# A change to a kernel

A Trainium2 kernel in Tile for eight cores. Each change is traced through the code before it is run; then its result is given, and at the end why.

## The inputs

From the reference program:

~~~python
kernel_name = 'mk_rec_standalone_d1_rec_r8_39ea29'
_drawn_inputs = setup_float32
def setup_float32(seed: int=0):
    np.random.seed(seed)
    _w = jnp.asarray
    def _rec_inputs():
        import jax
        import jax.numpy as jnp
        _rk = jax.random.key(0)
        r_features = jax.random.uniform(jax.random.fold_in(_rk, 1), (512, 2, 5128), jnp.float32, 0.0, 1)
        r_stm = 0.00782532 + 1.00527 * jax.random.normal(jax.random.fold_in(_rk, 2), (512, 2, 1), jnp.float32)
        return (r_features, r_stm)
    r_features, r_stm = _rec_inputs()
    def _L0_rec_setup():
        import jax, jax.numpy as jnp
        import numpy as np
        B, P, NUM_FEATURES, M = (512, 2, 5128, 512)
        key = jax.random.key(0)
        ks = jax.random.split(key, 8)
        return {'features': jax.random.uniform(ks[0], (B, P, NUM_FEATURES), dtype=jnp.float32), 'stm': jax.random.normal(ks[1], (B, P, 1), dtype=jnp.float32), 'W_ft': jax.random.normal(ks[2], (M, NUM_FEATURES), dtype=jnp.float32) * 0.01, 'b_ft': jax.random.normal(ks[3], (M,), dtype=jnp.float32) * 0.01, 'W1': jax.random.normal(ks[4], (32, 2 * M), dtype=jnp.float32) * 0.05, 'b1': jax.random.normal(ks[5], (32,), dtype=jnp.float32) * 0.05, 'W2': jax.random.normal(ks[6], (1, 32), dtype=jnp.float32) * 0.1, 'b2': jax.random.normal(ks[7], (1,), dtype=jnp.float32) * 0.1}
    _L0_rec_all = _L0_rec_setup()
    _L0_rec_in = {k: v for k, v in _L0_rec_all.items() if k in ('W_ft', 'b_ft', 'W1', 'b1', 'W2', 'b2')}
    del _L0_rec_all
    return {'r_features': r_features, 'r_stm': r_stm, 'L0_rec_W_ft': _L0_rec_in['W_ft'], 'L0_rec_b_ft': _L0_rec_in['b_ft'], 'L0_rec_W1': _L0_rec_in['W1'], 'L0_rec_b1': _L0_rec_in['b1'], 'L0_rec_W2': _L0_rec_in['W2'], 'L0_rec_b2': _L0_rec_in['b2']}
def setup_float32(seed=0):
    import zlib
    import numpy as np
    out = dict(_drawn_inputs(seed))
    spreads = {}
    factors = {'L0_rec_b_ft': 2.8}
    for name, (base, spread) in spreads.items():
        noise = np.random.default_rng([zlib.crc32(name.encode()), seed]).standard_normal(out[name].shape)
        drawn = base * np.exp(spread * noise) if base else spread * noise
        out[name] = jnp.asarray(drawn.astype(out[name].dtype))
    for name, factor in factors.items():
        out[name] = (out[name] * factor).astype(out[name].dtype)
    return out
def setup_inputs():
    return {k: jnp.asarray(v).astype(jnp.bfloat16) for k, v in setup_float32(0).items()}
~~~

## The kernel

This version passes the check below.

~~~python
from concourse import bass, mybir
from concourse.libnrt import (
    PhysicalAddress,
    get_dma_mask_from_physical,
    logical_to_physical_core_id,
)
from concourse.masks import make_identity
CHIP = 8
NODE = 128
AX = ("core_a", "core_b", "hbm")
KT = 5
FS = 641
PAIRS = [("A", 4), ("B", 6), ("C", 2)]
STEP = {2 * _j + _s: (_n, _q, _s) for _j, (_n, _q) in enumerate(PAIRS) for _s in range(2)}
STEP[6] = ("s", 1, 0)
def input_shard_spec():
    return {
        "L0_rec_W_ft": (None, AX),
        "r_stm": (AX, None, None),
    }
def _mask(src, dst, n):
    free = get_dma_mask_from_physical(src, dst)
    eng = [e for e in range(16) if free >> e & 1][:n]
    return sum(1 << e for e in eng), len(eng)
def kernel(tc, ins, outs):
    nc = tc.nc
    bf = mybir.dt.bfloat16
    f32 = mybir.dt.float32
    A = mybir.AluOpType
    ET = mybir.EngineType
    RELU = mybir.ActivationFunctionType.Relu
    COPY = mybir.ActivationFunctionType.Copy
    X, W = ins["r_features"], ins["L0_rec_W_ft"]
    Xr = X[:, :, :].rearrange("b p f -> (b p) f")
    out = outs[0]
    with (
        tc.sbuf_pool(name="s", bufs=1) as pool,
        tc.psum_pool(name="ring", bufs=4) as ring,
        tc.psum_pool(name="pone", bufs=1) as pone,
    ):
        wn = pool.tile([128, 4, FS], bf, name="wn")
        xn = [pool.tile([128, 640], bf, name=f"xn{s}") for s in range(2)]
        xp = {n: pool.tile([128, 8, 160], bf, name=f"xp{n}") for n in "BC"}
        xb = pool.tile([128, 4, 160], bf, name="xb")
        xo = pool.tile([128, 640], bf, name="xo")
        wt = pool.tile([128, KT, 512], bf, name="wt")
        xtc = pool.tile([128, KT, 256], bf, name="xtc")
        xt = {i: pool.tile([128, KT, 128], bf, name=f"xt{i}") for i in (0, 1, 2, 3, 6, 7)}
        xt |= {4 + s: xtc[:, :, 128 * s : 128 * s + 128] for s in range(2)}
        part = [pool.tile([128, 512], bf, name=f"part{s}") for s in range(6)]
        part += [pool.tile([128, 256], bf, name=f"part6{h}") for h in range(2)]
        recv = {f"{n}{j}": pool.tile([128, 512], bf, name=f"recv{n}{j}") for n, _ in PAIRS for j in range(2)}
        recv |= {f"s{h}": pool.tile([128, 256], bf, name=f"recvs{h}") for h in range(2)}
        slots = list(recv)
        sums = {n: pool.tile([128, 512], bf, name=f"sum{n}") for n in ("A", "B", "AB", "AC", "all")}
        ident = pool.tile([128, 128], bf, name="ident")
        diag = pool.tile([128, 128], bf, name="diag")
        junk = pool.tile([128, 512], bf, name="junk")
        xlt = pool.tile([9, 128], bf, name="xlt")
        stm_b = pool.tile([9, 128], bf, name="stm_b")
        xl9 = pool.tile([9, 128], bf, name="xl9")
        wl9 = pool.tile([9, 512], bf, name="wl9")
        wlr = pool.tile([1, 512], bf, name="wlr")
        stm_c = pool.tile([128, 1], bf, name="stm_c")
        stm_f = pool.tile([128, 1], f32, name="stm_f")
        w1n = pool.tile([128, 8, 32], bf, name="w1n")
        w1t = pool.tile([128, 8, 32], bf, name="w1t")
        b1r = pool.tile([1, 32], bf, name="b1r")
        b2r = pool.tile([1, 1], bf, name="b2r")
        w2c = pool.tile([32, 1], bf, name="w2c")
        ones = pool.tile([1, 64], bf, name="ones")
        warm = pool.tile([1, 64], bf, name="warm")
        l1 = [pool.tile([128, 128], bf, name=f"l1{h}") for h in range(4)]
        l2 = pool.tile([32, 64], bf, name="l2")
        res = pool.tile([1, 64], bf, name="res")
        clip = pool.tile([128, 128], f32, name="clip")
        one_c = pool.tile([128, 1], f32, name="one_c")
        gat = pool.tile([1, 8, 64], bf, name="gat")
        bank = [pone.tile([128, 512], f32, name=f"bank{h}") for h in range(4)]
        red = [t[:, 0:128] for t in bank]
        with (
            tc.manual_schedule(engines={ET.PE, ET.DVE, ET.Activation, ET.SP, ET.Pool}),
            tc.collective(
                replica_groups=[list(range(8))],
                shared_outs=[r[:] for r in recv.values()] + [gat[:], wl9[0:8, :]],
                sems=7,
            ) as cc,
        ):
            nc.vector.memset(xlt[:], 1.0)
            make_identity(nc, ident[:])
            def xor(p, s):
                return (p | s) - (p & s)
            def load_w(mb, eng):
                eng.dma_start(out=wn[:, mb, :], in_=W[128 * mb : 128 * mb + 128, :])
            load_w(0, nc.scalar)
            load_w(1, nc.scalar)
            pid = nc.sync.partition_id()
            f0 = pid * FS
            pair = ((pid + 4) & 6) * 128
            def load_a(s):
                nc.sync.dma_start(out=xn[s][:], in_=Xr[bass.ds(pair + 128 * s, 128), bass.ds(f0, 640)])
            load_a(0)
            load_w(2, nc.sync)
            load_w(3, nc.sync)
            load_a(1)
            def quarters(dst, row, n):
                for i in range(4):
                    nc.sync.dma_start(
                        out=dst[32 * i : 32 * i + 32],
                        in_=Xr[bass.ds(row, n), bass.ds(f0 + 160 * i, 160)].rearrange("(j b) c -> b j c", b=32),
                    )
            for n, q in PAIRS[1:]:
                quarters(xp[n], xor(pid & 6, q) * 128, 256)
            quarters(xb, xor(pid, 1) * 128, 128)
            nc.sync.dma_start(out=xo[:], in_=Xr[bass.ds(pid * 128, 128), bass.ds(f0, 640)])
            stm = ins["r_stm"][:, :, :].rearrange("b p o -> (b p o)")
            nc.gpsimd.dma_start(out=wlr[:], in_=W[:, 640:641].rearrange("m o -> o m"))
            nc.gpsimd.dma_start(out=stm_c[:], in_=stm.unsqueeze(1))
            nc.gpsimd.dma_start(out=stm_b[:], in_=stm.unsqueeze(0).to_broadcast([9, 128]))
            w1v = ins["L0_rec_W1"][:, :].rearrange("n (c i a) -> i n c a", i=4, a=32)
            for i in range(4):
                nc.sync.dma_start(out=w1n[32 * i : 32 * i + 32], in_=w1v[i])
            nc.sync.dma_start(
                out=xlt[0:8, :], in_=Xr[bass.ds(pid * 128, 128), 640 : 8 * FS : FS].rearrange("n r -> r n")
            )
            nc.sync.dma_start(out=wl9[8:9, :], in_=ins["L0_rec_b_ft"][:].unsqueeze(0))
            nc.sync.dma_start(out=b1r[:], in_=ins["L0_rec_b1"][:].unsqueeze(0))
            nc.sync.dma_start(out=b2r[:], in_=ins["L0_rec_b2"][:].unsqueeze(0))
            nc.sync.dma_start(out=w2c[:], in_=ins["L0_rec_W2"][:, :].rearrange("o k -> k o"))
            nc.vector.memset(junk[:], 0.0)
            nc.vector.memset(ones[:], 1.0)
            nc.vector.memset(one_c[:], 1.0)
            nc.vector.memset(gat[:], 0.0)
            nc.scalar.copy(warm[:], ones[:])
            idle = ring.tile([128, 512], f32, name="acc")
            for w in (512, 512, 512, 512, 256):
                nc.tensor.matmul(idle[:, 0:w], lhsT=junk[:, 0:128], rhs=junk[:, 0:w], start=True, stop=True)
            def transposes(src, dst, spec):
                v = src[:, 0:640].rearrange("p (c k) -> p k c", k=KT)
                for t, ks, copy in spec:
                    t = t[:].bitcast(bf)[:, 0 : 128 * len(ks)].rearrange("p (k c) -> p k c", c=128)
                    for k in ks:
                        nc.tensor.transpose(t[:, k - ks[0], :], v[:, k], ident[:])
                    copy(dst[:, ks[0] : ks[-1] + 1, :], t)
            def wcols(mb):
                return wt[:, :, 128 * mb : 128 * mb + 128]
            def dve_xpose(dst, src):
                v = src.rearrange("p j (a k) -> p k j a", k=KT)
                for k in range(KT):
                    nc.vector.transpose(dst[:, k, :], v[:, k])
            def acc():
                return ring.tile([128, 512], f32, name="acc")
            def mm(a, i, lo=0, hi=512):
                for k in range(KT):
                    nc.tensor.matmul(a, lhsT=xt[i][:, k, :], rhs=wt[:, k, lo:hi], start=k == 0, stop=k == KT - 1)
            def into_red(src, lo, dg, mb, last=False):
                nc.tensor.matmul(
                    red[mb], lhsT=src[:, lo : lo + 128], rhs=dg, start=False, stop=last, skip_group_check=True
                )
            sem = {n: cc.sems[{"A": 0, "B": 6, "C": 1 + (n == "C1")}.get(n[0], 3 + (n == "s1"))] for n in slots}
            cnt = {}
            def send(steps):
                for arm in tc.SwitchCoreId([ET.Pool], n=2 * NODE):
                    par = arm.node_id_4 & 1
                    rank = arm.logical % CHIP
                    base = arm.logical % NODE - rank
                    src = arm.pa.phys % NODE
                    for i in steps:
                        n, q, s = STEP[min(i, 6)]
                        if n == "s":
                            to, slot = rank ^ 1, f"s{i - 6}"
                        else:
                            to, slot = ((rank & 6) ^ q) + s, f"{n}{rank & 1}"
                        dst = logical_to_physical_core_id(base + to, par, trn_type="TRN2")
                        pa = PhysicalAddress.from_phys(dst)
                        mask, cnt[slot] = _mask(src, dst, 8 if q & 4 else 16)
                        cc.remote_dma(
                            recv[slot][:], part[i][:], remote_sem=sem[slot],
                            pid=pa.pnc, routing_id=pa.rid, dma_engine_mask=mask,
                        )
            def arrived(*names):
                cc.wait_inc(sem[names[0]], sum(cnt[n] for n in names), acquire=[recv[n][:] for n in names])
            def add(dst, x, y):
                nc.vector.tensor_tensor(dst[:], x[:], y[:], op=A.add)
            vcopy, scopy = nc.vector.tensor_copy, nc.scalar.copy
            lo, hi, full = range(0, 2), range(2, 5), range(0, 5)
            transposes(wn[:, 0, :], wcols(0), [(bank[0], full, vcopy)])
            transposes(wn[:, 1, :], wcols(1), [(bank[1], full, scopy)])
            transposes(xn[0], xt[0], [(bank[3], lo, scopy), (bank[2], hi, vcopy)])
            transposes(wn[:, 2, :], wcols(2), [(bank[0], full, vcopy)])
            transposes(wn[:, 3, :], wcols(3), [(bank[1], lo, scopy), (bank[3], hi, vcopy)])
            a = acc()
            mm(a[:, 0:256], 0, 0, 256)
            transposes(xn[1], xt[1], [(bank[2], lo, scopy), (bank[0], hi, vcopy)])
            mm(a[:, 256:512], 0, 256, 512)
            nc.scalar.copy(part[0][:], a[:])
            cc.remote_dma_broadcast_einops(
                wl9[0:8, :], wlr[:], remote_sem=cc.sems[0], repeat="R p f -> S (R p) f"
            )
            nc.scalar.copy(stm_f[:], stm_c[:])
            nc.scalar.activation(diag[:], ident[:], COPY, scale=stm_f[:, 0:1])
            for i in (2, 3):
                dve_xpose(xt[i], xp["B"][:, 4 * i - 8 : 4 * i - 4, :])
            dve_xpose(xtc, xp["C"][:])
            for i in range(1, 4):
                a = acc()
                mm(a[:], i)
                nc.scalar.copy(part[i][:], a[:])
            dve_xpose(xt[6], xb[:])
            for i in range(4, 6):
                a = acc()
                mm(a[:], i)
                nc.scalar.copy(part[i][:], a[:])
            v = xo[:].rearrange("p (c k) -> p k c", k=KT)
            for k in range(KT):
                t = bank[k // 4][:, 128 * (k % 4) : 128 * (k % 4) + 128]
                nc.tensor.matmul(t, lhsT=v[:, k], rhs=diag[:], start=True, stop=True)
            scopy(xt[7][:, 0:4, :], bank[0][:].rearrange("p (k c) -> p k c", c=128))
            scopy(xt[7][:, 4, :], bank[1][:, 0:128])
            for h in range(2):
                a = acc()
                mm(a[:, 0:256], 6, 256 * h, 256 * h + 256)
                nc.scalar.copy(part[6 + h][:], a[:, 0:256])
            send(range(8))
            first = ("A0", "A1")
            cc.wait_inc(
                sem["A0"], 16 + sum(cnt[n] for n in first), acquire=[recv[n][:] for n in first] + [wl9[0:8, :]]
            )
            arrived("B0", "B1")
            for n in ("C0", "C1", "s0", "s1"):
                arrived(n)
            add(sums["A"], recv["A0"], recv["A1"])
            add(sums["B"], recv["B0"], recv["B1"])
            add(sums["AB"], sums["A"], sums["B"])
            nc.vector.tensor_tensor(xl9[:], xlt[:], stm_b[:], op=A.mult)
            nc.vector.transpose(w1t[:].rearrange("p c n -> p (c n)"), w1n[:].rearrange("p c n -> p (c n)"))
            for mb in range(4):
                for k in range(KT):
                    nc.tensor.matmul(
                        red[mb], lhsT=wt[:, k, 128 * mb : 128 * mb + 128],
                        rhs=xt[7][:, k, :],
                        start=k == 0, stop=False, skip_group_check=True,
                    )
            add(sums["AC"], sums["AB"], recv["C0"])
            add(sums["all"], sums["AC"], recv["C1"])
            for mb in range(4):
                into_red(wl9, 128 * mb, xl9[:], mb)
            ps2 = acc()[0:32, 0:64]
            ps3 = acc()[0:1, 0:64]
            for mb in range(4):
                into_red(recv[f"s{mb // 2}"], 128 * (mb % 2), diag[:], mb)
            for mb in range(4):
                into_red(sums["all"], 128 * mb, diag[:], mb, True)
                if mb == 1:
                    nc.scalar.activation(clip[:], red[mb], RELU, bias=one_c[:], scale=-1.0)
                    nc.scalar.activation(l1[mb][:], clip[:], RELU, bias=one_c[:], scale=-1.0)
                else:
                    nc.vector.tensor_scalar(l1[mb][:], red[mb], 0.0, 1.0, op0=A.max, op1=A.min)
            nc.tensor.matmul(ps2, lhsT=b1r[:], rhs=ones[:], start=True, stop=False)
            nc.tensor.matmul(ps3, lhsT=b2r[:], rhs=ones[:], start=True, stop=False)
            for mb in range(4):
                for p in range(2):
                    nc.tensor.matmul(
                        ps2, lhsT=w1t[:, 4 * p + mb, :], rhs=l1[mb][:, p::2],
                        start=False, stop=(mb == 3 and p == 1),
                    )
            nc.vector.tensor_scalar(l2[:], ps2, 0.0, 1.0, op0=A.max, op1=A.min)
            nc.tensor.matmul(ps3, lhsT=w2c[:], rhs=l2[:], start=False, stop=True)
            nc.vector.tensor_copy(res[:], ps3)
            for arm in tc.SwitchCoreId([ET.Pool], n=2 * NODE):
                par = arm.node_id_4 & 1
                rank = arm.logical % CHIP
                base = arm.logical % NODE - rank
                dst = logical_to_physical_core_id(base, par, trn_type="TRN2")
                pa = PhysicalAddress.from_phys(dst)
                mask, n = _mask(arm.pa.phys % NODE, dst, 16)
                mask &= -mask
                cc.remote_dma(
                    gat[:, rank, :], res[:], remote_sem=cc.sems[5],
                    pid=pa.pnc, routing_id=pa.rid, dma_engine_mask=mask,
                )
            for arm in tc.SwitchCoreId([ET.Pool], n=2 * NODE):
                if arm.logical % CHIP == 0:
                    cc.wait_inc(cc.sems[5], 8, acquire=[gat[:]])
        nc.sync.dma_start(out=out[:, :].rearrange("(x n) o -> x (n o)", x=1), in_=gat[:].rearrange("p r n -> p (r n)"))
~~~

## The check

Each version is built for the chip and then run in the instruction-level simulator with its race detector on. The run must end, and the outputs must be finite and agree with the reference within bounds. A version can fail by a data race, a semaphore race, a deadlock, NaN or inf, wrong values, a read of memory that it has not written, or a refusal by the build. The simulator fills memory that was never written with NaN and refuses most reads of bytes that still belong to an earlier tile. Tile gives a tile its slot at its first write; tiles of one tag take their slots in the order in which the code first writes them, while other ready work may be reordered; a deadlock over slots is found when the kernel is built.

## Change 1, to the kernel above

~~~diff
--- before.py
+++ after.py
@@ -58,8 +58,8 @@
         junk = pool.tile([128, 512], bf, name="junk")
         xlt = pool.tile([9, 128], bf, name="xlt")
         stm_b = pool.tile([9, 128], bf, name="stm_b")
-        xl9 = pool.tile([9, 128], bf, name="xl9")
-        wl9 = pool.tile([9, 512], bf, name="wl9")
+        xl9 = pool.tile([128, 128], bf, name="xl9")
+        wl9 = pool.tile([128, 512], bf, name="wl9")
         wlr = pool.tile([1, 512], bf, name="wlr")
         stm_c = pool.tile([128, 1], bf, name="stm_c")
         stm_f = pool.tile([128, 1], f32, name="stm_f")
@@ -87,21 +87,26 @@
             ) as cc,
         ):
             nc.vector.memset(xlt[:], 1.0)
+            nc.vector.memset(wl9[:], 0.0)
+            nc.vector.memset(xl9[:], 0.0)
             make_identity(nc, ident[:])
             def xor(p, s):
                 return (p | s) - (p & s)
             def load_w(mb, eng):
                 eng.dma_start(out=wn[:, mb, :], in_=W[128 * mb : 128 * mb + 128, :])
-            load_w(0, nc.scalar)
-            load_w(1, nc.scalar)
+            load_w(0, nc.sync)
+            load_w(1, nc.sync)
             pid = nc.sync.partition_id()
             f0 = pid * FS
-            pair = ((pid + 4) & 6) * 128
+            pid2 = nc.scalar.partition_id()
+            pair = ((pid2 + 4) & 6) * 128
             def load_a(s):
-                nc.sync.dma_start(out=xn[s][:], in_=Xr[bass.ds(pair + 128 * s, 128), bass.ds(f0, 640)])
+                nc.scalar.dma_start(
+                    out=xn[s][:], in_=Xr[bass.ds(pair + 128 * s, 128), bass.ds(pid2 * FS, 640)]
+                )
             load_a(0)
-            load_w(2, nc.sync)
-            load_w(3, nc.sync)
+            load_w(2, nc.scalar)
+            load_w(3, nc.scalar)
             load_a(1)
             def quarters(dst, row, n):
                 for i in range(4):
@@ -117,12 +122,12 @@
             nc.gpsimd.dma_start(out=wlr[:], in_=W[:, 640:641].rearrange("m o -> o m"))
             nc.gpsimd.dma_start(out=stm_c[:], in_=stm.unsqueeze(1))
             nc.gpsimd.dma_start(out=stm_b[:], in_=stm.unsqueeze(0).to_broadcast([9, 128]))
+            nc.sync.dma_start(
+                out=xlt[0:8, :], in_=Xr[bass.ds(pid * 128, 128), 640 : 8 * FS : FS].rearrange("n r -> r n")
+            )
             w1v = ins["L0_rec_W1"][:, :].rearrange("n (c i a) -> i n c a", i=4, a=32)
             for i in range(4):
                 nc.sync.dma_start(out=w1n[32 * i : 32 * i + 32], in_=w1v[i])
-            nc.sync.dma_start(
-                out=xlt[0:8, :], in_=Xr[bass.ds(pid * 128, 128), 640 : 8 * FS : FS].rearrange("n r -> r n")
-            )
             nc.sync.dma_start(out=wl9[8:9, :], in_=ins["L0_rec_b_ft"][:].unsqueeze(0))
             nc.sync.dma_start(out=b1r[:], in_=ins["L0_rec_b1"][:].unsqueeze(0))
             nc.sync.dma_start(out=b2r[:], in_=ins["L0_rec_b2"][:].unsqueeze(0))
@@ -232,7 +237,7 @@
             add(sums["A"], recv["A0"], recv["A1"])
             add(sums["B"], recv["B0"], recv["B1"])
             add(sums["AB"], sums["A"], sums["B"])
-            nc.vector.tensor_tensor(xl9[:], xlt[:], stm_b[:], op=A.mult)
+            nc.vector.tensor_tensor(xl9[0:9, :], xlt[:], stm_b[:], op=A.mult)
             nc.vector.transpose(w1t[:].rearrange("p c n -> p (c n)"), w1n[:].rearrange("p c n -> p (c n)"))
             for mb in range(4):
                 for k in range(KT):
@@ -242,27 +247,29 @@
                         start=k == 0, stop=False, skip_group_check=True,
                     )
             add(sums["AC"], sums["AB"], recv["C0"])
-            add(sums["all"], sums["AC"], recv["C1"])
+            for h in range(2):
+                c = slice(256 * h, 256 * h + 256)
+                nc.vector.tensor_tensor(sums["all"][:, c], sums["AC"][:, c], recv[f"s{h}"][:], op=A.add)
             for mb in range(4):
                 into_red(wl9, 128 * mb, xl9[:], mb)
             ps2 = acc()[0:32, 0:64]
             ps3 = acc()[0:1, 0:64]
             for mb in range(4):
-                into_red(recv[f"s{mb // 2}"], 128 * (mb % 2), diag[:], mb)
+                into_red(recv["C1"], 128 * mb, diag[:], mb)
             for mb in range(4):
                 into_red(sums["all"], 128 * mb, diag[:], mb, True)
-                if mb == 1:
+                if mb == 0:
                     nc.scalar.activation(clip[:], red[mb], RELU, bias=one_c[:], scale=-1.0)
                     nc.scalar.activation(l1[mb][:], clip[:], RELU, bias=one_c[:], scale=-1.0)
                 else:
                     nc.vector.tensor_scalar(l1[mb][:], red[mb], 0.0, 1.0, op0=A.max, op1=A.min)
             nc.tensor.matmul(ps2, lhsT=b1r[:], rhs=ones[:], start=True, stop=False)
             nc.tensor.matmul(ps3, lhsT=b2r[:], rhs=ones[:], start=True, stop=False)
-            for mb in range(4):
+            for mb in (1, 2, 3, 0):
                 for p in range(2):
                     nc.tensor.matmul(
                         ps2, lhsT=w1t[:, 4 * p + mb, :], rhs=l1[mb][:, p::2],
-                        start=False, stop=(mb == 3 and p == 1),
+                        start=False, stop=(mb == 0 and p == 1),
                     )
             nc.vector.tensor_scalar(l2[:], ps2, 0.0, 1.0, op0=A.max, op1=A.min)
             nc.tensor.matmul(ps3, lhsT=w2c[:], rhs=l2[:], start=False, stop=True)
~~~

### Trace

1. The hunks, in diff order.
- `xl9` and `wl9` grow from 9 to 128 partitions. Columns stay 128 and 512 in bf16.
- Two new DVE memsets, `nc.vector.memset(wl9[:], 0.0)` and `nc.vector.memset(xl9[:], 0.0)`, come inside the collective, after the memset of `xlt`.
- `load_w(0)` and `load_w(1)` move to SP. `load_w(2)`, `load_w(3)` and both `load_a` move to ACT, with a second register `pid2`.
- The `xlt[0:8]` DMA moves ahead of the four `w1n` DMAs.
- The `xl9` product writes `xl9[0:9, :]`.
- `sums["all"]` becomes AC plus `s0`/`s1`, by column halves. `C1` goes through PE into `red`.
- The ACT clip moves from mb 1 to mb 0, and the `ps2` order becomes 1, 2, 3, 0 with stop at mb 0.

2. Space. A tile of fewer partitions reserves its bytes on all 128, so `wl9` stays at 1024 B per partition and `xl9` at 256 B. Nothing grows.

3. Are all rows of the wider matmul written? `into_red(wl9, 128 * mb, xl9[:], mb)` now contracts K=128. In `xl9`, the memset writes rows 0-127 and the product then writes rows 0-8 from `xlt` and `stm_b`, both [9,128]. Rows 9-127 stay 0. In `wl9`, rows 0-7 come from the broadcast, row 8 from the `b_ft` DMA, and rows 9-127 from the memset. The extra products are 0 times 0, so there is no NaN and the value is the same. The output is [128,128] in `red[mb]`, as before.

4. Local order on `wl9`. The memset is on DVE, and the row-8 DMA on SP comes later in the code with overlapping bytes. Tile tracks that write after write and makes the DMA wait. The core's own broadcast names `wl9[0:8, :]`, so the local instruction can be held behind the local memset too. On one core the order is complete.

5. Remote order on `wl9`. `wl9[0:8, :]` is in `shared_outs`, and `cc.remote_dma_broadcast_einops(wl9[0:8, :], wlr[:], remote_sem=cc.sems[0], ...)` writes row r of every core's `wl9` from core r. In the version before the change no local instruction wrote rows 0-7. Now each core's DVE does. What makes core 3's write into core 0 come after core 0's memset?
- Core 3's broadcast runs on Pool. Its source is `wlr`, filled by a Pool DMA from core 3's own `W`. Nothing from core 0's DVE feeds it.
- Core 3's local dependence is on core 3's memset, not on core 0's.
- The first waits on arrivals, such as `cc.wait_inc(sem["A0"], 16 + ...)`, come after the broadcast, so no data from core 0 precedes it.
- What remains is the collective's own ready signal. The collective is given `shared_outs` at entry, and the memset is written after entry. If the signal goes out at entry, it says nothing of a DVE instruction that follows it. The code that places it is not printed.

6. Does `gat` settle this? `nc.vector.memset(gat[:], 0.0)` is also inside the collective, on a shared buffer. But the remote write to `gat` on rank 0 sends `res`, which depends on sums that need received data. Rank 0's `part` tiles go out after its `wt` copies, and `vcopy` runs on DVE after the `gat` memset. Rank 0's data therefore reaches some peers directly.

7. That covers direct receivers only, so the other ranks need a check. Rank 5 waits for `16 + cnt` on `sem["A0"]`, which includes the `wl9` row that rank 0's Pool broadcasts. That broadcast precedes rank 0's `part` copies. Rank 0 sends to pairs 4, 6 and 2 and to rank 1: STEP gives q in {4, 6, 2} with s 0 and 1, so ranks 4, 5, 6, 7, 2 and 3, and `rank ^ 1` is 1. All seven peers receive a `part` from rank 0. The order for `gat` therefore follows from data alone, and it gives `wl9` no cover. The `wl9` broadcast has no such chain: it is the first message sent.

8. Timing could hide the overlap in practice: the memset is near the head of DVE's queue, and `wlr` needs a DMA of about 2 µs first. That is no ordering, and a race detector looks for ordering. Also, if the memset landed late it would zero rows already received.

9. Queue moves. `pid2` is read on ACT and used only in ACT DMAs: `pair + 128 * s` and `pid2 * FS`. For pid 0, `pair` is 512; for pid 7, (11 & 6) = 2 gives 256. These match the old addresses. SP still holds `pid` and `f0` for `quarters`, `xo` and `xlt`. Plain DMAs on ACT are HWDGE. Closed.

10. `xlt` is set to 1.0 and rows 0-7 are then loaded. The move keeps that order and names the same tile. `w1n` is only delayed.

11. The sum. Before: AB + C0 + C1 through `sums["all"]`, plus `s` by PE. Now: AC + s, with C1 by PE. For h=0, columns 0-255 take `s0`; for h=1, columns 256-511 take `s1`. `into_red(recv["C1"], 128 * mb, ...)` covers columns 0, 128, 256 and 384 of 512. All six `arrived` waits and the A wait precede these reads. The total has the same eight contributions, with `xt[7]` local. Two bf16 inputs in SBUF on DVE are legal.

12. The tail. mb 0 goes through ACT as relu(1 - relu(1 - x)), which is the same clip. `clip` has one use. The `ps2` group starts at `b1r`, ends at mb=0, p=1, and all four `l1` tiles are read after being written. `ps2` and `ps3` sit in separate `acc` slots. Bank accesses between PE and readers are serialized by Tile.

13. Weighing. Values, shapes, space and queues close. The riskiest new access is the memset of `wl9[0:8]`, which no printed line orders before the peers' broadcast into the same bytes. It is safe only if the collective's ready signal is tied to a memset written after entry. The forecast is a data race on `wl9`, with a pass as the alternative if that signal waits for the memset.

Verdict before the run: it fails with a data race (chance of passing: 41 in 100).

### Result

The version failed with a data race.

~~~text
concourse.bass_interp.WorkerRaceCondition: Worker process crashed during simulation: 1 (exit code 1), 2 (exit code 1), 3 (exit code 1), 5 (exit code 1), 6 (exit code 1), 7 (exit code 1), 8 (exit code 1)
Worker 1 raised bass_rust.RaceCondition: Multi-core race on wl9_145: prior op issued by core 0, current op issued by core 3 (detected on core 0)
WRITE(wl9_145) without proper synchronization with prior op WRITE(wl9_145) which is core 0 DVE instruction #2, but this WRITE is only synchronized with core 0 DVE instructions through #0.
Prior Instruction I-175 : DVE Memset wait:S[DMAHOSTGEN0_88]>=16 out=[dt.uint32@wl9_145_set:[[256, 128], [1, 256]]] mode=Const constant=0  update:S[DVE_88]++1 layer=timed_kernel
Current Instruction I-278 :  PL RemoteDMABroadcastHostgenTriggerAnt wait:S[monotonic_255]>=R[Pool_monotonic_255_cnt] out=[dt.bfloat16@wl9_145_set:[[512, 8], [1, 512]]] in=[dt.bfloat16@wlr_146_set:[[512, 1], [1, 512]]] contiguous_bytes=1024 remote_sem=101 remote_sem_name=collective_0_88 local_sem_update=SyncUpdate(sync_type='semaphore', id=129, ant_name='DMAHOSTGEN1_88', update_mode='sem-add-imm', update_value=16, update_reg=None) src_stride_d=0 src_stride_i=0 src_stride_j=0 dst_stride_s=262144 dst_stride_i=0 dst_stride_j=0 dim_i=1 dim_j=1 dst_shared=False cce=0 cce_dtype=0 replica_group_size=8 [cut]
Prior Instruction Traceback:
File "kernel.py", line 90, in kernel
nc.vector.memset(wl9[:], 0.0)
Current Instruction Traceback:
File "kernel.py", line 202, in kernel
cc.remote_dma_broadcast_einops(
~~~

## Trying a fix

Step 5 found it. Core 0's prior write is `nc.vector.memset(wl9[:], 0.0)`, DVE instruction #2; core 3's broadcast is ordered only behind DVE #0. The memset must precede the collective's entry, so that core 0's ready signal for `shared_outs` covers it.

~~~diff
--- before.py
+++ after.py
@@ -79,4 +79,5 @@
         bank = [pone.tile([128, 512], f32, name=f"bank{h}") for h in range(4)]
         red = [t[:, 0:128] for t in bank]
+        nc.vector.memset(wl9[:], 0.0)
         with (
             tc.manual_schedule(engines={ET.PE, ET.DVE, ET.Activation, ET.SP, ET.Pool}),
@@ -88,5 +89,4 @@
         ):
             nc.vector.memset(xlt[:], 1.0)
-            nc.vector.memset(wl9[:], 0.0)
             nc.vector.memset(xl9[:], 0.0)
             make_identity(nc, ident[:])
~~~

The memset now comes before the collective takes `wl9[0:8, :]`, so the ready signal likely waits for it as an earlier local write, and every peer's broadcast follows that signal. Rows 9 to 127 stay zero, and row 8's DMA still follows. No tile or count changes. The risk is that the signal ignores earlier DVE writes, or that another race was hidden; `gat` keeps its data chain from rank 0. Chance of passing: 87 in 100.

The patched version passed the check.

The pass bears out that moving the memset before the collective's entry puts every peer's broadcast behind it; that the ready signal carries this order is inferred from the pass, and the patched version was not run on a chip. The patch cures the fault and keeps the whole change. If that inference holds, it gives up one freedom: each core's ready signal now follows that core's memset of `wl9`. `gat` needs no mending, as step 7 shows.

## Why change 1 failed

A remote write needs an order after the receiver's earlier write of the same bytes. The rule comes from the message; the order given at the collective's entry covers what is written before the entry, as the run bears out. Before the change the broadcasts alone wrote rows 0-7, so there was no local write to order.

On a chip no harm is shown by the message, but nothing in the code orders the two writes: if the memset landed late it would zero rows already received.

The trace in hindsight. The forecast was right, by the right cause. Step 5 decided it, and left open when the collective's ready signal goes out. The message shows that the push is not ordered after a memset written inside the collective, and the patched version passes with the memset before it.

Two steps hold a false statement. Step 7: "That broadcast precedes rank 0's `part` copies" fails for `part[0]`: `nc.scalar.copy(part[0][:], a[:])` stands before the broadcast and runs on another engine. The step's seven receivers recount correctly. Step 11: "All six `arrived` waits" should be five calls: one for B0 with B1, and four in the loop.

To carry over. When a change adds a local write of a tile that peers write, check, for exactly the rows the remote write covers, whether the collective's entry, or data or a signal from the receiving core, orders each remote write that should follow it after it.
